# A change to a kernel

A Trainium2 kernel in raw Bass for eight cores. Each change is traced through the code before it is run; then its result is given, and at the end why.

## The inputs

From the reference program:

~~~python
kernel_name = 'mk_flamingo_gated_d1_seqx_r8_4e82dc'
~~~

The reference program's inputs, by name, type and shape, before any split over the cores:

~~~text
x: float32 [128, 64, 128]
ctx_1024: float32 [128, 64, 128]
mask_BxS2_bf1: bool [128, 64]
g_xattn: float32 [1]
g_ffn: float32 [1]
L0_xattn_gm: float32 [128]
L0_xattn_bm: float32 [128]
L0_xattn_gl: float32 [128]
L0_xattn_bl: float32 [128]
L0_xattn_Wq: float32 [128, 1024]
L0_xattn_Wk: float32 [128, 1024]
L0_xattn_Wv: float32 [128, 1024]
L0_xattn_Wo: float32 [1024, 128]
L0_ffn_U1: float32 [128, 32]
L0_ffn_V1: float32 [32, 512]
L0_ffn_b1: float32 [512]
L0_ffn_U2: float32 [512, 32]
L0_ffn_V2: float32 [32, 128]
L0_ffn_b2: float32 [128]
~~~

## The kernel

This version passes the check below. Parts that the changes do not touch are left out, as marked.

~~~python
from contextlib import ExitStack
import numpy as np
import concourse.bass as bass
from concourse import mybir
F32 = mybir.dt.float32
F32R = mybir.dt.float32r
BF16 = mybir.dt.bfloat16
U8 = mybir.dt.uint8
ALU = mybir.AluOpType
ACT = mybir.ActivationFunctionType
AX_X = mybir.AxisListType.X
NCORES = 8
P = 128
EPS = 1e-5
MASKED = 3.0e38
WARMING = 18
KEPT_WARM = 3
THIRDS = 3
FIRST = 1
GM, BM, GL, BL, G_XATTN, G_FFN, B1 = 0, 1, 2, 3, 4, 5, 6
GAMMA, BETA, B2 = 0, 1, 2
def flamingo_gated_block(
    nc: bass.Bass,
    kv_in: bass.AP,
    x_in: bass.AP,
    mask: bass.AP,
    wqT: bass.AP,
    wkT: bass.AP,
    wvT: bass.AP,
    wo: bass.AP,
    cols: bass.AP,
    rows: bass.AP,
    u1: bass.AP,
    v1: bass.AP,
    u2: bass.AP,
    v2: bass.AP,
    out: bass.AP,
):
    NG, _, GB, D = kv_in.shape
    NB = NG * GB
    F = mask.shape[0] // NB
    Q = P - F
    KV = F + Q
    NC = 2 * wqT.shape[2]
    H = 2 * NC
    DH = P // 2
    R3, DFF = v1.shape
    FC, RANK = u2.shape[1:]
    GT = GB * Q
    TG = GT // P
    HB = NC // 2
    W2 = H * Q // 2
    SCALE = float(DH) ** -0.5
    N_COLS, N_ROWS = cols.shape[1], rows.shape[1]
    assert D == P and Q == DH and W2 == 512 and 2 * GT == 512 and FC == 4 and NG == 4 and TG == 2
    assert R3 == THIRDS * RANK and FC * RANK == P
    def wait(eng, sem, count):
        if count > 0:
            eng.wait_ge(sem, count)
    with ExitStack() as stack:
        def sb(name, shape, dt=F32):
            return stack.enter_context(nc.sbuf_tensor(name, shape, dt))
        def sem(name):
            return stack.enter_context(nc.semaphore(name))
        w_qk = sb("w_qk", [P, 2, NC, D])
        w_vo = sb("w_vo", [P, 2, NC, D])
        raw = sb("raw", [P, NB, D])
        x1 = sb("x1", [P, NB // 2, D])
        kv = sb("kv", [P, 2, GB, D])
        kv_hi = sb("kv_hi", [P, 2, GB, D], F32R)
        kv_lo = sb("kv_lo", [P, 2, GB, D], F32R)
        kvT = sb("kvT", [P, 2, GB, KV])
        latT_hi = sb("latT_hi", [P, 2, GB, Q], F32R)
        latT_lo = sb("latT_lo", [P, 2, GB, Q], F32R)
        a_hi = sb("a_hi", [P, H, D], F32R)
        a_lo = sb("a_lo", [P, H, D], F32R)
        b_hi = sb("b_hi", [P, H, D], F32R)
        b_lo = sb("b_lo", [P, H, D], F32R)
        tT = sb("tT", [P, 2, GB, H, Q])
        probs = sb("probs", [P, 2, NC, KV])
        pt_hi = sb("pt_hi", [P, H * Q], F32R)
        pt_lo = sb("pt_lo", [P, H * Q], F32R)
        u_hi = sb("u_hi", [P, 2, H, GB, Q], F32R)
        u_lo = sb("u_lo", [P, 2, H, GB, Q], F32R)
        yT = sb("yT", [P, GT])
        v1_stack = sb("v1_stack", [R3, DFF], F32R)
        u1_sb = sb("u1_sb", [P, R3])
        u1_hi = sb("u1_hi", [P, R3], F32R)
        u1_lo = sb("u1_lo", [P, R3], F32R)
        u2_sb = sb("u2_sb", [P, FC, RANK])
        v2_sb = sb("v2_sb", [P, D])
        ident = sb("ident", [P, P])
        col = sb("col", [P, N_COLS])
        row = sb("row", [P, N_ROWS, D])
        b2_gated = sb("b2_gated", [P, D])
        mask_u8 = sb("mask_u8", [P, NB, F], U8)
        mask_add = sb("mask_add", [P, NB, F])
        tanh_g = sb("tanh_g", [P, 2])
        gelu_table = sb("gelu_table", [P, 1])
        var_mul = sb("var_mul", [P, 1])
        var_add = sb("var_add", [P, 1])
        kv_st = sb("kv_st", [P, 2, GB, 6])
        kv_mv = sb("kv_mv", [P, 2, GB, 2])
        kv_w = sb("kv_w", [P, 2, GB])
        kv_r = sb("kv_r", [P, 2, GB])
        x1_st = sb("x1_st", [P, 2, TG, 6])
        x1_mv = sb("x1_mv", [P, 2, TG, 2])
        x1_w = sb("x1_w", [P, 2, TG])
        x1_r = sb("x1_r", [P, 2, TG])
        minus_half = sb("minus_half", [P, GB])
        neg_max = sb("neg_max", [P, 2, NC])
        sums = sb("sums", [P, 2, NC])
        rsum = sb("rsum", [P, 2, NC])
        v1_sb = w_qk[0:R3, 1, 0:FC, :].rearrange("p c d -> p (c d)")
        gelu = w_qk[:, :, :, :].rearrange("p a (c t) d -> p a c (t d)", c=FC)
        xhat = w_vo[:, 0, :, :]
        x1_b2 = w_vo[:, 1, :, :]
        pt_first = x1[:, :, :].rearrange("p t d -> p (t d)")
        fin = raw[:, 0:NB // 2, :]
        ones = tT[:, 1, 0, 0:4, :].rearrange("p h q -> p (h q)").bitcast(BF16)
        xT_hi = a_lo[:, 0:2 * TG, :].rearrange("p (e t) d -> p e (t d)", e=2)
        xT_lo = a_lo[:, 2 * TG:4 * TG, :].rearrange("p (e t) d -> p e (t d)", e=2)
        r_stack = a_lo[0:R3, 4 * TG:6 * TG, :].rearrange("p (e t) d -> p e (t d)", e=2)
        b_sum = (raw[:, NB // 2:NB // 2 + 4, :], raw[:, NB // 2 + 4:NB // 2 + 8, :], kv[:, 1, :, :], kvT[:, 0, :, :])
        u_last = tT[:, 0, :, :, :].rearrange("p b h q -> p (b h q)").rearrange("p (h b q) -> p h b q", h=H, b=GB)
        s_sb = kv[:, 0, :, :].rearrange("p (e t) d -> p e (t d)", e=2)
        r_mid, r_end = slice(RANK, 2 * RANK), slice(2 * RANK, R3)
        def of_unit(tile, n):
            m = n // 2
            return tile[:, :, :].rearrange("p (c e) d -> p e c d", e=2)[:, n % 2, 4 * m:4 * m + 4, :]
        def tiles_of(i):
            first = TG * i if i < NG - 1 else TG * (NG - 1) + i - (NG - 1)
            return range(first, first + (TG if i < NG - 1 else 1))
        def in_pair(i):
            first = tiles_of(i)[0] % TG
            return min(i, NG - 1) % 2, slice(first, first + len(tiles_of(i)))
        def by_head(bank):
            return bank[:, :].rearrange("p (c d) -> p c d", d=D)
        bank = [stack.enter_context(nc.psum_tensor(f"bank{n}", [P, 512], F32)) for n in range(8)]
        sc_bank, tr_bank, u_bank, t_bank, y_bank = bank[0:2], bank[2:4], bank[4:6], bank[6], bank[7]
        FOLD_A = bank[0:4]
        T0_BANKS = [bank[n] for n in (4, 5, 6, 7)]
        T0_ON_ACT = (0, 2, 4, 5, 6)
        KVT_BANKS = [t_bank, tr_bank[0], y_bank, t_bank]
        FOLD_B = [bank[n] for n in (4, 5, 7, 5)]
        XT_BANKS = [t_bank, t_bank, t_bank, y_bank, y_bank]
        YN_BANKS = [t_bank, t_bank, y_bank]
        Y_LAST = bank[0:2]
        H_BANKS = [(bank[n], bank[n + 1]) for n in (2, 2, 2, 0)]
        s_bank = bank[4]
        O_BANKS = [bank[n] for n in (5, 5, 5, 5, 6)]
# ... lines 152 to 188 left out
        t_done = sem("t_done")
        t_out = sem("t_out")
        scores_done = sem("scores_done")
        masked = sem("masked")
        max_done = sem("max_done")
        exp_done = sem("exp_done")
        rsum_done = sem("rsum_done")
        probs_done = sem("probs_done")
# ... lines 197 to 206 left out
        y_last_done = sem("y_last_done")
        x1_done = sem("x1_done")
        x1_stats = sem("x1_stats")
        x1_mean_var = sem("x1_mean_var")
        x1_var = sem("x1_var")
        x1_rstd = sem("x1_rstd")
        half_done = sem("half_done")
        xhat_done = sem("xhat_done")
        x1_b2_done = sem("x1_b2_done")
        xT_done = sem("xT_done")
        xT_hi_done = sem("xT_hi_done")
        xT_lo_done = sem("xT_lo_done")
        ffn_hi_done = sem("ffn_hi_done")
        ffn_lo_done = sem("ffn_lo_done")
        r_done = sem("r_done")
        r_hi_done = sem("r_hi_done")
        r_lo_done = sem("r_lo_done")
        h_done = sem("h_done")
        s_done = sem("s_done")
        s_out = sem("s_out")
        gelu_done = sem("gelu_done")
        o_done = sem("o_done")
        fin_done = sem("fin_done")
        stored = sem("stored")
        RAW_OF = (0, 1, 2, 2)
        block = stack.enter_context(nc.Block())
        @block.sync
        def _(sp):
            sp.dma_start(raw[0:DH, 0:GB, :], kv_in[0, 0:DH, :, :]).then_inc(raw_in[0], 16)
            for n in range(2):
                pairs = slice(NC // 2 * n, NC // 2 * (n + 1))
                sp.dma_start(w_qk[:, 1, pairs, :], wkT[n]).then_inc(wqk_in[n], 16)
            sp.wait_ge(wqk_in[0], 32)
            sp.dma_start(mask_u8[:, :, :].rearrange("p b f -> p (b f)"),
                         mask.partition_broadcast(P)).then_inc(mask_in, 16)
            sp.dma_start(row[:, :, :], rows).then_inc(rows_in, 16)
            sp.dma_start(raw[:, GB:2 * GB, :], kv_in[1]).then_inc(raw_in[1], 16)
            for i, w in enumerate((wvT, wo)):
                sp.dma_start(w_vo[:, i, :, :], w).then_inc(wvo_in, 16)
            sp.dma_start(raw[:, 2 * GB:NB, :].rearrange("p (g b) d -> p g b d", b=GB),
                         kv_in[2:NG].rearrange("g p b d -> p g b d")).then_inc(raw_in[2], 16)
            sp.wait_ge(fold_a, 4)
            for dst, src in ((u1_sb[:, :], u1), (v1_sb, v1), (u2_sb[:, :, :], u2), (v2_sb[:, :], v2)):
                sp.dma_start(dst, src).then_inc(ffn_w_in, 16)
            sp.wait_ge(u_done, 2 * FIRST)
            sp.dma_start(x1[:, :, :], x_in).then_inc(x_in_done, 16)
            for i in range(NG + 1):
                tiles = slice(tiles_of(i)[0], tiles_of(i)[-1] + 1)
                sp.wait_ge(fin_done, i + 1)
                sp.dma_start(out[:, tiles, :], fin[:, tiles, :]).then_inc(stored, 16)
            sp.wait_ge(stored, 16 * (NG + 1))
        @block.tensor
        def _(pe):
            def split3(dst, w_hi, w_lo, m_hi, m_lo, first=True, last=True):
                pe.matmul(dst, w_hi, m_hi, start=first, stop=False)
                pe.matmul(dst, w_hi, m_lo, start=False, stop=False)
                return pe.matmul(dst, w_lo, m_hi, start=False, stop=last)
            def fold(dst, n, j, left, right):
                c, rows_of = 4 * (n // 2) + j, slice(DH * (n % 2), DH * (n % 2 + 1))
                return pe.matmul(dst[:, j * P:(j + 1) * P], left[rows_of, c, :], right[rows_of, c, :],
                                 start=True, stop=True)
            def kv_transposes(g):
# ... lines 269 to 275 left out
                elif g == 3:
                    pe.wait_ge(t_out, NC * (g - 1))
                for b in range(GB):
                    mm = pe.transpose(KVT_BANKS[g][:, b * P:(b + 1) * P], raw[:, GB * g + b, :], ident[:, :])
                mm.then_inc(kvT_done, 1)
            def t_pair(dst, g, p):
                for n in range(2):
                    h = 2 * p + n
                    mm = split3(dst[:, n * GT:(n + 1) * GT], a_hi[:, h, :], a_lo[:, h, :],
                                latT_hi[:, g % 2, :, :].rearrange("p b q -> p (b q)"),
                                latT_lo[:, g % 2, :, :].rearrange("p b q -> p (b q)"))
                return mm
            def t_first(p):
                if p == 0:
                    pe.wait_ge(latT_lo_done, 1)
                if p % 4 == 0:
                    pe.wait_ge(a_lo_done, p // 2 + 2)
                if p == 2:
                    pe.wait_ge(kvT_out, 2)
                elif p >= 4:
                    pe.wait_ge(t0_out_act if p % 2 == 0 else t0_out_dve, (p - 4) // 2 + 1)
                t_pair(T0_BANKS[p % 4], 0, p).then_inc(t0_done, 1)
            def scores(s, h):
                g, k = s // GB, s % GB
                if g == 0:
                    if k == 0:
                        pe.wait_ge(t0_out_act, 2 if h == 0 else len(T0_ON_ACT))
                        pe.wait_ge(t0_out_dve, 2 if h == 0 else NC - len(T0_ON_ACT))
                elif k == 0 and h == 0:
                    pe.wait_ge(t_out, NC * g)
                wait(pe, exp_done, 2 * (s - 1) + h + 1)
                for n in range(HB):
# ... lines 308 to 312 left out
            def t_beside(g, p):
                if p == 0:
# ... lines 315 to 317 left out
                    elif g == 2:
                        pe.wait_ge(t_out, NC)
                    else:
                        pe.wait_ge(kvT_out, 2 * g + 2)
                else:
                    pe.wait_ge(t_out, NC * (g - 1) + p)
                    if p == NC - 2:
                        wait(pe, x1_done, g - 2)
                t_pair(t_bank, g, p).then_inc(t_done, 1)
            def u_half(s, h):
# ... lines 328 to 335 left out
                wait(pe, u_lo_done if s <= NB - GB else u_hi_done, 2 * (s - 1) + h + 1)
                half = slice(h * W2, (h + 1) * W2)
                if s < FIRST:
                    mm = pe.matmul(u_bank[h][:, :], kv[:, 0, b, :], pt_first[:, half], start=True, stop=True)
# ... lines 340 to 342 left out
            def p_transposes(s, h):
                if s == 0 and h == 0:
                    pe.wait_ge(kvT_out, 4)
                wait(pe, pT_lo_done, 2 * (s - 1) + h + 1)
                pe.wait_ge(probs_done, 2 * s + h + 1)
                for n in range(HB):
                    mm = pe.transpose(tr_bank[h][:, n * P:(n + 1) * P], probs[:, s % 2, HB * h + n, :], ident[:, :])
                mm.then_inc(pT_done, 1)
            def y_quarter(g, c):
# ... lines 352 to 357 left out
                for h in range(H // 4 * c, H // 4 * (c + 1)):
                    mm = split3(y_bank[:, 0:GT], b_hi[:, h, :], b_lo[:, h, :],
                                u_hi[:, g % 2, h, :, :].rearrange("p b q -> p (b q)"),
                                u_lo[:, g % 2, h, :, :].rearrange("p b q -> p (b q)"),
# ... lines 362 to 364 left out
            def y_transposes(g):
                pe.wait_ge(yT_out, g + 1)
                if g == 0:
                    pe.wait_ge(t_out, NC * (g + 2) + 6)
                elif g == 1:
                    pe.wait_ge(xT_lo_done, 1)
                for t in range(TG):
                    mm = pe.transpose(YN_BANKS[g][:, t * P:(t + 1) * P], yT[:, t * P:(t + 1) * P], ident[:, :])
                mm.then_inc(y_nat, 1)
            def y_last(t, n):
                pe.wait_ge(u_hi_done, 2 * (NB - GB + 2 * (t + 1)) - 1 + n)
                if n == 0:
                    pe.wait_ge(exp_done, 2 * NB - 1 + t)
                    pe.wait_ge(b_sum_done, 4)
                for h in range(H // 2 * n, H // 2 * (n + 1)):
                    mm = pe.matmul(Y_LAST[t][:, 0:D],
                                   u_last[:, h, 2 * t:2 * t + 2, :].rearrange("p b q -> p (b q)"), b_sum[h // 4][:, h % 4, :],
                                   start=(h == 0), stop=(h == H - 1))
                if n == 1:
                    mm.then_inc(y_last_done, 1)
            def x_transposes(i):
                pe.wait_ge(xhat_done, i + 1)
                if i == 0:
                    pe.wait_ge(t_out, NC * (NG - 1))
                elif i < NG - 1:
                    pe.wait_ge(r_lo_done, i)
                elif i == NG:
                    pe.wait_ge(xT_lo_done, NG)
                for tile in tiles_of(i):
                    t = tile % TG
                    mm = pe.transpose(XT_BANKS[i][:, t * P:(t + 1) * P], xhat[:, tile, :], ident[:, :])
                mm.then_inc(xT_done, 1)
            def r_product(g):
                if g == 0:
                    pe.wait_ge(ffn_lo_done, 2)
                    pe.wait_ge(x1_done, 2)
                pe.wait_ge(xT_lo_done, g + 1 if g < NG - 1 else NG + 1)
                split3(XT_BANKS[g][0:R3, GT:2 * GT], u1_hi[:, :], u1_lo[:, :], xT_hi[:, g % 2, :],
                       xT_lo[:, g % 2, :]).then_inc(r_done, 1)
            def h_half(g, n):
                if n == 0:
                    pe.wait_ge(r_lo_done, g + 1)
                if g == 0:
                    pe.wait_ge(pT_lo_done, 2 * NB - 1 + n)
                elif g == 3:
                    pe.wait_ge(x1_done, NG + n)
                else:
                    pe.wait_ge(gelu_done, FC * (g - 1) + 2 * (n + 1))
                for i in range(2):
                    c = slice((2 * n + i) * P, (2 * n + i + 1) * P)
                    mm = pe.matmul(H_BANKS[g][n][:, i * GT:(i + 1) * GT], v1_stack[:, c], r_stack[:, g % 2, :],
                                   start=True, stop=True)
                mm.then_inc(h_done, 1)
            def s_product(g):
                pe.wait_ge(gelu_done, FC * (g + 1))
                if g == 0:
                    pe.wait_ge(u_hi_done, 2 * NB - 1)
                else:
                    pe.wait_ge(s_out, g)
                for c in range(FC):
                    mm = pe.matmul(s_bank[c * RANK:(c + 1) * RANK, 0:GT], u2_sb[:, c, :], gelu[:, g % 2, c, :],
                                   start=True, stop=True)
                mm.then_inc(s_done, 1)
            def ffn_out(i):
                pe.wait_ge(s_out, i + 1)
                if i == 0:
                    pe.wait_ge(u_hi_done, 2 * NB)
                elif i < NG:
                    pe.wait_ge(fin_done, i)
                for tile in tiles_of(i):
                    t = tile % TG
                    mm = pe.matmul(O_BANKS[i][:, t * P:(t + 1) * P], s_sb[:, in_pair(i)[0], t * P:(t + 1) * P],
                                   v2_sb[:, :], start=True, stop=True)
                mm.then_inc(o_done, 1)
            def b_fold(m):
                if m == 0:
                    pe.wait_ge(wvo_in, 32)
                    pe.wait_ge(t0_out_act, 4)
                else:
                    pe.wait_ge(b_lo_done, 2)
                    pe.wait_ge(t0_out_dve, NC - len(T0_ON_ACT))
                for j in range(4):
                    for n in (2 * m, 2 * m + 1):
                        mm = fold(FOLD_B[n], n, j, w_vo[:, 0, :, :], w_vo[:, 1, :, :])
                        if j == 3:
                            mm.then_inc(fold_b, 1)
            def a_fold(m):
                pe.wait_ge(wqk_in[m], 32)
                for j in range(4):
                    for n in (2 * m, 2 * m + 1):
                        mm = fold(FOLD_A[n], n, j, w_qk[:, 0, :, :], w_qk[:, 1, :, :])
                        if j == 3:
                            mm.then_inc(fold_a, 1)
            def keep_warm(n):
                for _ in range(n):
                    pe.matmul(y_bank[:, :], ones[:, 0:P], ones[:, :], start=True, stop=True)
# ... lines 461 to 645 left out
        def _(act):
            def kvT_rows(g):
                return KVT_BANKS[g][:, :].rearrange("p (b f) -> p b f", b=GB)
            def latents(g):
                e = g % 2
                wait(act, scores_done, 2 * GB * (g - 1))
                if g == 0:
                    act.wait_ge(cols_in, 16)
                act.wait_ge(kvT_done, g + 1)
                act.activation(latT_hi[:, e, :, :], kvT_rows(g)[:, :, F:KV], ACT.Identity, scale=col[:, GL:GL + 1],
                               bias=col[:, BL:BL + 1]).then_inc(latT_hi_done, 1)
                act.activation(kvT[:, e, :, F:KV], kvT_rows(g)[:, :, F:KV], ACT.Identity, scale=col[:, GL:GL + 1],
                               bias=col[:, BL:BL + 1]).then_inc(kvT_out, 1)
            def context(g):
                act.activation(kvT[:, g % 2, :, 0:F], kvT_rows(g)[:, :, 0:F], ACT.Identity, scale=col[:, GM:GM + 1],
                               bias=col[:, BM:BM + 1]).then_inc(kvT_out, 1)
            def a_hi_part(n):
                act.wait_ge(fold_a, n + 1)
                act.activation(of_unit(a_hi, n), by_head(FOLD_A[n]), ACT.Copy, scale=SCALE).then_inc(a_hi_done, 1)
            def t_to_sbuf(src, e, p):
                return act.activation(tT[:, e, :, 2 * p:2 * p + 2, :].rearrange("p b h q -> p h b q"),
                                      src[:, :].rearrange("p (h b q) -> p h b q", h=2, b=GB), ACT.Copy)
            def t_first(p):
                act.wait_ge(t0_done, p + 1)
                t_to_sbuf(T0_BANKS[p % 4], 0, p).then_inc(t0_out_act, 1)
            def t_beside(g, p):
                if p == 0:
                    wait(act, scores_done, 2 * GB * (g - 1))
                act.wait_ge(t_done, NC * (g - 1) + p + 1)
                t_to_sbuf(t_bank, g % 2, p).then_inc(t_out, 1)
            def exp_half(s, h):
                e = s % 2
                act.wait_ge(max_done, 2 * s + h + 1)
                wait(act, pT_done, 2 * (s - 2) + h + 1)
                for n in range(HB):
                    c = HB * h + n
                    mm = act.activation(probs[:, e, c, :], sc_bank[h][:, n * P:(n + 1) * P], ACT.Exp,
                                        bias=neg_max[:, e, c:c + 1], accum_out=sums[:, e, c:c + 1])
                mm.then_inc(exp_done, 1)
            def pt_hi_half(s, h):
                wait(act, u_done, 2 * (s - 1) + h + 1)
                act.wait_ge(pT_done, 2 * s + h + 1)
                act.activation(pt_hi[:, h * W2:(h + 1) * W2], tr_bank[h][:, :], ACT.Copy).then_inc(pT_hi_done, 1)
            def u_hi_half(s, h):
                if s == 2 * GB and h == 0:
                    act.wait_ge(y_done, 1)
                if s == NB - GB and h == 0:
                    act.wait_ge(scores_done, 2 * (NB - GB))
                act.wait_ge(u_done, 2 * s + h + 1)
                heads = slice(H // 2 * h, H // 2 * (h + 1))
                dst = u_hi[:, s // GB % 2, heads, s % GB, :] if s < NB - GB else u_last[:, heads, s % GB, :]
                act.activation(dst, u_bank[h][:, :].rearrange("p (h q) -> p h q", q=Q), ACT.Copy).then_inc(u_hi_done, 1)
            def y_to_sbuf(g):
                act.wait_ge(y_done, g + 1)
                wait(act, y_nat, g)
                act.activation(yT[:, :], y_bank[:, 0:GT], ACT.Copy).then_inc(yT_out, 1)
            def b_hi_part(n):
                act.wait_ge(fold_b, n + 1)
                act.activation(of_unit(b_hi, n), by_head(FOLD_B[n]), ACT.Copy).then_inc(b_hi_done, 1)
            def xT_hi_part(i):
                e, t = in_pair(i)
                cols_of = slice(t.start * P, t.stop * P)
                act.wait_ge(xT_done, i + 1)
                act.activation(xT_hi[:, e, cols_of], XT_BANKS[i][:, cols_of], ACT.Copy).then_inc(xT_hi_done, 1)
            def r_hi_part(g):
                act.wait_ge(r_done, g + 1)
                act.activation(r_stack[:, g % 2, :], XT_BANKS[g][0:R3, GT:2 * GT], ACT.Copy).then_inc(r_hi_done, 1)
            def load_exp_table():
                act.wait_ge(half_done, 1)
                act.activation(gelu_table[:, :], minus_half[:, 0:1], ACT.Tanh)
            def gates():
                act.wait_ge(cols_in, 16)
                act.activation(tanh_g[:, :], col[:, G_XATTN:G_FFN + 1], ACT.Tanh).then_inc(gates_done, 1)
            def load_gelu_table():
                act.activation(gelu_table[:, :], tanh_g[:, 0:1], ACT.Gelu_apprx_tanh)
            def gelu_chunk(g, c):
                if c % 2 == 0:
                    act.wait_ge(h_done, 2 * g + c // 2 + 1)
                if c == 0:
                    wait(act, s_done, g - 1)
                act.activation(gelu[:, g % 2, c, :], H_BANKS[g][c // 2][:, (c % 2) * GT:(c % 2 + 1) * GT],
                               ACT.Gelu_apprx_tanh, bias=col[:, B1 + c:B1 + c + 1]).then_inc(gelu_done, 1)
            act.dma_start(raw[DH:P, 0:GB, :], kv_in[0, DH:P, :, :]).then_inc(raw_in[0], 16)
            act.dma_start(col[:, :], cols).then_inc(cols_in, 16)
            for n in range(2):
                pairs = slice(NC // 2 * n, NC // 2 * (n + 1))
                act.dma_start(w_qk[:, 0, pairs, :], wqT[n]).then_inc(wqk_in[n], 16)
            load_exp_table()
            latents(0)
            a_hi_part(0)
            a_hi_part(1)
            a_hi_part(2)
            gates()
            a_hi_part(3)
            context(0)
            t_first(0)
            t_first(2)
            t_first(4)
            t_first(5)
# ... lines 745 to 864 left out
            u_hi_half(12, 1)
            exp_half(15, 0)
            exp_half(15, 1)
            y_to_sbuf(2)
            u_hi_half(13, 0)
            pt_hi_half(14, 0)
            pt_hi_half(14, 1)
            u_hi_half(13, 1)
            xT_hi_part(1)
            pt_hi_half(15, 0)
            pt_hi_half(15, 1)
            u_hi_half(14, 0)
            u_hi_half(14, 1)
            u_hi_half(15, 0)
            r_hi_part(1)
            u_hi_half(15, 1)
            load_gelu_table()
            gelu_chunk(0, 0)
            gelu_chunk(0, 1)
            gelu_chunk(0, 2)
            gelu_chunk(0, 3)
            gelu_chunk(1, 0)
            xT_hi_part(2)
            xT_hi_part(3)
            gelu_chunk(1, 1)
            gelu_chunk(1, 2)
            r_hi_part(2)
            xT_hi_part(4)
            gelu_chunk(1, 3)
            r_hi_part(3)
            gelu_chunk(2, 0)
            gelu_chunk(2, 1)
            gelu_chunk(2, 2)
            gelu_chunk(2, 3)
            gelu_chunk(3, 0)
            gelu_chunk(3, 1)
            gelu_chunk(3, 2)
            gelu_chunk(3, 3)
        @block.vector
        def _(dve):
            def statistics(g):
                dve.wait_ge(raw_in[RAW_OF[g]], 32 if g == 0 else 16)
                for b in range(GB):
                    mm = dve.bn_stats(kv_st[:, g % 2, b, :], raw[:, GB * g + b, :])
                mm.then_inc(ln_stats, 1)
            def mean_var(g):
                dve.wait_ge(ln_stats, g + 1)
                for b in range(GB):
                    mm = dve.bn_aggr(kv_mv[:, g % 2, b, :], kv_st[:, g % 2, b, :])
                mm.then_inc(ln_mean_var, 1)
            def variance(g):
                dve.wait_ge(ln_mean_var, g + 1)
                dve.tensor_scalar(kv_w[:, g % 2, :], kv_mv[:, g % 2, :, 1], var_mul[:, 0:1], var_add[:, 0:1],
                                  ALU.mult, ALU.add).then_inc(ln_var, 1)
            def standardise(g):
                e = g % 2
                dve.wait_ge(ln_rstd, g + 1)
                for b in range(GB):
                    mm = dve.tensor_scalar(raw[:, GB * g + b, :], raw[:, GB * g + b, :], kv_mv[:, e, b, 0:1],
                                           kv_r[:, e, b:b + 1], ALU.subtract, ALU.mult)
                mm.then_inc(z_done, 1)
            def lat_lo(g):
                dve.wait_ge(kvT_out, 2 * g + 1)
                dve.tensor_tensor(latT_lo[:, g % 2, :, :], kvT[:, g % 2, :, F:KV], latT_hi[:, g % 2, :, :].bitcast(F32),
                                  ALU.subtract).then_inc(latT_lo_done, 1)
            def a_lo_part(n):
                dve.wait_ge(a_hi_done, n + 1)
                dve.scalar_tensor_tensor(of_unit(a_lo, n), by_head(FOLD_A[n]), SCALE, of_unit(a_hi, n).bitcast(F32),
                                         ALU.mult, ALU.subtract).then_inc(a_lo_done, 1)
            def b_lo_part(n):
                dve.wait_ge(b_hi_done, n + 1)
                dve.tensor_tensor(of_unit(b_lo, n), by_head(FOLD_B[n]), of_unit(b_hi, n).bitcast(F32),
                                  ALU.subtract).then_inc(b_lo_done, 1)
            def t_first(p):
                dve.wait_ge(t0_done, p + 1)
                dve.tensor_copy(tT[:, 0, :, 2 * p:2 * p + 2, :].rearrange("p b h q -> p h b q"),
                                T0_BANKS[p % 4][:, :].rearrange("p (h b q) -> p h b q", h=2, b=GB)
                                ).then_inc(t0_out_dve, 1)
            def mask_half(s, h):
                if s == 0:
                    dve.wait_ge(mask_done, 1)
                dve.wait_ge(scores_done, 2 * s + h + 1)
                v = sc_bank[h][:, :].rearrange("p (n f) -> p n f", n=HB)[:, :, 0:F]
                dve.tensor_tensor(v, v, mask_add[:, s, :].unsqueeze(1).to_broadcast([P, HB, F]),
                                  ALU.add).then_inc(masked, 1)
            def max_half(s, h):
                dve.wait_ge(masked, 2 * s + h + 1)
                dve.tensor_reduce(neg_max[:, s % 2, HB * h:HB * (h + 1)],
                                  sc_bank[h][:, :].rearrange("p (n f) -> p n f", n=HB), AX_X, ALU.max,
                                  negate=True).then_inc(max_done, 1)
            def rsum_half(s, h):
                dve.wait_ge(exp_done, 2 * s + h + 1)
                half = slice(HB * h, HB * (h + 1))
                dve.reciprocal(rsum[:, s % 2, half], sums[:, s % 2, half]).then_inc(rsum_done, 1)
            def pt_half(s, h):
                wait(dve, u_done, 2 * (s - 1) + h + 1)
                dve.wait_ge(pT_done, 2 * s + h + 1)
                dve.tensor_copy(pt_first[:, h * W2:(h + 1) * W2], tr_bank[h][:, :]).then_inc(pT_lo_done, 1)
            def pt_lo_half(s, h):
                half = slice(h * W2, (h + 1) * W2)
                dve.wait_ge(pT_hi_done, 2 * (s - FIRST) + h + 1)
                dve.tensor_tensor(pt_lo[:, half], tr_bank[h][:, :], pt_hi[:, half].bitcast(F32),
                                  ALU.subtract).then_inc(pT_lo_done, 1)
            def u_lo_half(s, h):
                e, b, heads = s // GB % 2, s % GB, slice(H // 2 * h, H // 2 * (h + 1))
                dve.wait_ge(u_hi_done, 2 * s + h + 1)
                dve.tensor_tensor(u_lo[:, e, heads, b, :], u_bank[h][:, :].rearrange("p (h q) -> p h q", q=Q),
                                  u_hi[:, e, heads, b, :].bitcast(F32), ALU.subtract).then_inc(u_lo_done, 1)
            def add_attention(i):
                tiles = slice(tiles_of(i)[0], tiles_of(i)[-1] + 1)
                if i < NG - 1:
                    dve.wait_ge(y_nat, i + 1)
                    y = YN_BANKS[i][:, 0:GT]
                else:
                    dve.wait_ge(y_last_done, i - (NG - 1) + 1)
                    y = Y_LAST[i - (NG - 1)][:, 0:D]
                if i == 0:
                    dve.wait_ge(x_in_done, 16)
                    dve.wait_ge(gates_done, 1)
                dve.scalar_tensor_tensor(x1[:, tiles, :], y.rearrange("p (t d) -> p t d", d=D), tanh_g[:, 0:1],
                                         x1[:, tiles, :], ALU.mult, ALU.add).then_inc(x1_done, 1)
            def x1_statistics(i):
                dve.wait_ge(x1_done, i + 1)
                for tile in tiles_of(i):
                    mm = dve.bn_stats(x1_st[:, in_pair(i)[0], tile % TG, :], x1[:, tile, :])
                mm.then_inc(x1_stats, 1)
            def x1_mean(i):
                dve.wait_ge(x1_stats, i + 1)
                for tile in tiles_of(i):
                    e = in_pair(i)[0]
                    mm = dve.bn_aggr(x1_mv[:, e, tile % TG, :], x1_st[:, e, tile % TG, :])
                mm.then_inc(x1_mean_var, 1)
            def x1_variance(i):
                e, t = in_pair(i)
                dve.wait_ge(x1_mean_var, i + 1)
                dve.tensor_scalar(x1_w[:, e, t], x1_mv[:, e, t, 1], EPS, None, ALU.add).then_inc(x1_var, 1)
            def x1_normalised(i):
                dve.wait_ge(x1_rstd, i + 1)
                for tile in tiles_of(i):
                    e, t = in_pair(i)[0], tile % TG
                    mm = dve.tensor_scalar(xhat[:, tile, :], x1[:, tile, :], x1_mv[:, e, t, 0:1],
                                           x1_r[:, e, t:t + 1], ALU.subtract, ALU.mult)
                mm.then_inc(xhat_done, 1)
            def xT_lo_part(i):
                e, t = in_pair(i)
                cols_of = slice(t.start * P, t.stop * P)
                dve.wait_ge(xT_hi_done, i + 1)
                dve.tensor_tensor(xT_lo[:, e, cols_of], XT_BANKS[i][:, cols_of], xT_hi[:, e, cols_of].bitcast(F32),
                                  ALU.subtract).then_inc(xT_lo_done, 1)
            def ffn_lo():
                dve.wait_ge(ffn_hi_done, 1)
                dve.tensor_tensor(u1_lo[:, :], u1_sb[:, :], u1_hi[:, :].bitcast(F32),
                                   ALU.subtract).then_inc(ffn_lo_done, 1)
                dve.tensor_tensor(v1_stack[r_end, :], v1_sb[r_end, :], v1_stack[r_end, :].bitcast(F32),
                                   ALU.subtract).then_inc(ffn_lo_done, 1)
            def r_lo_part(g):
                dve.wait_ge(r_hi_done, g + 1)
                dve.tensor_tensor(r_stack[r_mid, g % 2, :], XT_BANKS[g][r_mid, GT:2 * GT],
                                  r_stack[r_mid, g % 2, :].bitcast(F32), ALU.subtract).then_inc(r_lo_done, 1)
            def s_to_sbuf(i):
                e, t = in_pair(i)
                cols_of = slice(t.start * P, t.stop * P)
                dve.wait_ge(s_done, min(i, NG - 1) + 1)
                wait(dve, o_done, min(i, NG - 1) - 1)
                dve.tensor_copy(s_sb[:, e, cols_of], s_bank[:, cols_of]).then_inc(s_out, 1)
            def finish(i):
                t = in_pair(i)[1]
                tiles = slice(tiles_of(i)[0], tiles_of(i)[-1] + 1)
                dve.wait_ge(o_done, i + 1)
                dve.wait_ge(x1_b2_done, min(i, NG - 1) + 1)
                o = O_BANKS[i][:, t.start * P:t.stop * P]
                dve.scalar_tensor_tensor(fin[:, tiles, :], o.rearrange("p (t d) -> p t d", d=D), tanh_g[:, 1:2],
                                         x1_b2[:, tiles, :], ALU.mult, ALU.add).then_inc(fin_done, 1)
# ... lines 1038 to 1199 left out
            rsum_half(12, 0)
            rsum_half(12, 1)
            u_lo_half(9, 1)
            mask_half(13, 1)
            max_half(13, 1)
            u_lo_half(10, 0)
            pt_lo_half(11, 0)
            pt_lo_half(11, 1)
            rsum_half(13, 0)
            mask_half(14, 0)
            max_half(14, 0)
            xT_lo_part(0)
            rsum_half(13, 1)
            u_lo_half(10, 1)
            u_lo_half(11, 0)
            pt_lo_half(12, 0)
            mask_half(14, 1)
            add_attention(1)
            x1_statistics(1)
            max_half(14, 1)
            u_lo_half(11, 1)
            pt_lo_half(12, 1)
            x1_mean(1)
            mask_half(15, 0)
            x1_variance(1)
            max_half(15, 0)
            mask_half(15, 1)
            rsum_half(14, 0)
            rsum_half(14, 1)
            max_half(15, 1)
            pt_lo_half(13, 0)
            pt_lo_half(13, 1)
            r_lo_part(0)
            rsum_half(15, 0)
            x1_normalised(1)
# ... lines 1235 to 1272 left out
        def _(pool):
            def norm_half(s, h):
                pool.wait_ge(rsum_done, 2 * s + h + 1)
                v = probs[:, s % 2, HB * h:HB * (h + 1), :]
                pool.tensor_tensor(v, v, rsum[:, s % 2, HB * h:HB * (h + 1)].unsqueeze(2).to_broadcast([P, HB, KV]),
                                   ALU.mult).then_inc(probs_done, 1)
            def scale_rows(g):
                if g == 0:
                    pool.wait_ge(rows_in, 16)
                pool.wait_ge(z_done, g + 1)
                if g == 2:
                    pool.wait_ge(u_done, 2 * FIRST)
                if g >= 2:
                    pool.wait_ge(kv_lo_done, g - 1)
                pool.tensor_tensor(kv[:, g % 2, :, :], raw[:, GB * g:GB * (g + 1), :],
                                   row[:, GAMMA:GAMMA + 1, :].to_broadcast([P, GB, D]), ALU.mult).then_inc(kv_scaled, 1)
            def shift_rows(g):
                pool.wait_ge(kv_scaled, g + 1)
                pool.tensor_tensor(kv[:, g % 2, :, :], kv[:, g % 2, :, :],
                                   row[:, BETA:BETA + 1, :].to_broadcast([P, GB, D]), ALU.add).then_inc(kv_done, 1)
            def rows_hi(g):
                pool.wait_ge(kv_done, g + 1)
                wait(pool, u_done, 2 * GB * (g - 1))
                pool.tensor_copy(kv_hi[:, g % 2, :, :], kv[:, g % 2, :, :]).then_inc(kv_hi_done, 1)
            def rows_lo(g):
                pool.wait_ge(kv_hi_done, g + 1)
                pool.tensor_tensor(kv_lo[:, g % 2, :, :], kv[:, g % 2, :, :], kv_hi[:, g % 2, :, :].bitcast(F32),
                                   ALU.subtract).then_inc(kv_lo_done, 1)
            def x1_with_b2(g):
                tiles = slice(TG * g, TG * (g + 1))
                if g == 0:
                    pool.wait_ge(b2_done, 1)
                pool.wait_ge(x1_done, g + 1 if g < NG - 1 else NG + 1)
                pool.tensor_tensor(x1_b2[:, tiles, :], x1[:, tiles, :],
                                   b2_gated[:, :].unsqueeze(1).to_broadcast([P, TG, D]), ALU.add).then_inc(x1_b2_done, 1)
            def rstd(g):
                if g == 0:
                    pool.wait_ge(half_done, 1)
                pool.wait_ge(ln_var, g + 1)
                pool.tensor_tensor(kv_r[:, g % 2, :], kv_w[:, g % 2, :], minus_half[:, :], ALU.pow).then_inc(ln_rstd, 1)
            def mask_rows():
                pool.wait_ge(mask_in, 16)
                pool.tensor_scalar(mask_add[:, :, :].rearrange("p b f -> p (b f)"),
                                   mask_u8[:, :, :].rearrange("p b f -> p (b f)"), -1.0, MASKED, ALU.add,
                                   ALU.mult).then_inc(mask_done, 1)
            def b2_gate():
                pool.wait_ge(gates_done, 1)
                pool.wait_ge(rows_in, 16)
                pool.tensor_scalar(b2_gated[:, :], row[:, B2, :], tanh_g[:, 1:2], None, ALU.mult).then_inc(b2_done, 1)
            def ffn_hi():
                pool.wait_ge(ffn_w_in, 64)
                pool.tensor_copy(u1_hi[:, :], u1_sb[:, :])
                pool.tensor_copy(v1_stack[:, :], v1_sb).then_inc(ffn_hi_done, 1)
            def x1_scale(i):
                e, t = in_pair(i)
                pool.wait_ge(x1_var, i + 1)
                pool.tensor_tensor(x1_r[:, e, t], x1_w[:, e, t], minus_half[:, t], ALU.pow).then_inc(x1_rstd, 1)
            def b_sum_part(n):
                heads = slice(4 * n, 4 * (n + 1))
                if n == 0:
                    pool.wait_ge(kvT_done, NG)
                    pool.wait_ge(kv_scaled, NG)
                    pool.wait_ge(b_lo_done, 4)
                elif n == 2:
                    pool.wait_ge(kv_lo_done, NG)
                elif n == 3:
                    pool.wait_ge(scores_done, 2 * (NB - GB))
                pool.tensor_tensor(b_sum[n], b_hi[:, heads, :].bitcast(F32), b_lo[:, heads, :].bitcast(F32),
                                   ALU.add).then_inc(b_sum_done, 1)
            pool.memset(minus_half[:, :], -0.5).then_inc(half_done, 1)
            pool.memset(ident[:, :], 0.0).then_inc(ident_zero, 1)
# ... lines 1344 to 1385 left out
            b_sum_part(1)
            rows_hi(3)
            norm_half(9, 0)
            rows_lo(2)
            rows_lo(3)
            norm_half(9, 1)
            norm_half(10, 0)
            b_sum_part(2)
            b_sum_part(3)
            norm_half(10, 1)
            x1_scale(0)
            norm_half(11, 0)
            norm_half(11, 1)
            norm_half(12, 0)
            x1_with_b2(0)
            norm_half(12, 1)
            norm_half(13, 0)
            norm_half(13, 1)
            x1_with_b2(1)
            x1_scale(1)
            norm_half(14, 0)
            norm_half(14, 1)
            norm_half(15, 0)
            norm_half(15, 1)
            x1_with_b2(2)
            x1_scale(2)
            x1_scale(3)
            x1_with_b2(3)
            x1_scale(4)
def kernel(x, ctx_1024, mask_BxS2_bf1, g_xattn, g_ffn, L0_xattn_gm, L0_xattn_bm, L0_xattn_gl, L0_xattn_bl,
           L0_xattn_Wq, L0_xattn_Wk, L0_xattn_Wv, L0_xattn_Wo, L0_ffn_U1, L0_ffn_V1, L0_ffn_b1, L0_ffn_U2,
           L0_ffn_V2, L0_ffn_b2):
    import concourse.bacc as bacc
    from concourse.bass_utils import run_bass_kernel_spmd
    x, ctx, mask = np.asarray(x), np.asarray(ctx_1024), np.asarray(mask_BxS2_bf1)
    B, Q, D = x.shape
    F = ctx.shape[1]
    NB = B // NCORES
    def by_pair_of_heads(w):
        return np.ascontiguousarray(np.asarray(w).reshape(-1, P, D).transpose(1, 0, 2))
    def in_halves(w):
        return np.ascontiguousarray(by_pair_of_heads(w).reshape(P, 2, -1, D).transpose(1, 0, 2, 3))
    def down(v, n=P):
        return np.broadcast_to(np.asarray(v).reshape(1, -1), (n, np.asarray(v).size))
    cols = np.concatenate([np.asarray(v).reshape(-1, P).T for v in (L0_xattn_gm, L0_xattn_bm, L0_xattn_gl, L0_xattn_bl)]
                          + [down(g_xattn), down(g_ffn), np.asarray(L0_ffn_b1).reshape(-1, P).T], axis=1)
    rows = np.stack([np.concatenate([down(L0_xattn_gm, F), down(L0_xattn_gl, Q)]),
                     np.concatenate([down(L0_xattn_bm, F), down(L0_xattn_bl, Q)]), down(L0_ffn_b2)], axis=1)
    u1, u2 = np.asarray(L0_ffn_U1), np.asarray(L0_ffn_U2)
    shared = {
        "wqT": in_halves(np.asarray(L0_xattn_Wq).T), "wkT": in_halves(np.asarray(L0_xattn_Wk).T),
        "wvT": by_pair_of_heads(np.asarray(L0_xattn_Wv).T), "wo": by_pair_of_heads(L0_xattn_Wo),
        "cols": np.ascontiguousarray(cols), "rows": np.ascontiguousarray(rows),
        "u1": np.tile(u1, (1, THIRDS)), "v1": np.tile(np.asarray(L0_ffn_V1), (THIRDS, 1)),
        "u2": np.ascontiguousarray(u2.reshape(-1, P, u2.shape[1]).transpose(1, 0, 2)),
        "v2": np.tile(np.asarray(L0_ffn_V2), (u2.shape[0] // P, 1)),
    }
    maps = []
    for c in range(NCORES):
        mine = slice(NB * c, NB * (c + 1))
        keys = np.concatenate([ctx[mine], x[mine]], axis=1)
        maps.append({
            "kv_in": np.ascontiguousarray(keys.reshape(-1, 4, P, D).transpose(0, 2, 1, 3)),
            "x_in": np.ascontiguousarray(x[mine].reshape(NB // 2, 2 * Q, D).transpose(1, 0, 2)),
            "mask": np.ascontiguousarray(mask[mine]).view(np.uint8).reshape(-1),
        } | shared)
    nc = bacc.Bacc("TRN2", target_bir_lowering=False)
    names = ["kv_in", "x_in", "mask", "wqT", "wkT", "wvT", "wo", "cols", "rows", "u1", "v1", "u2", "v2"]
    args = [nc.dram_tensor(n, maps[0][n].shape, mybir.dt.from_np(maps[0][n].dtype), kind="ExternalInput").ap()
            for n in names]
    out = nc.dram_tensor("out", maps[0]["x_in"].shape, F32, kind="ExternalOutput").ap()
    flamingo_gated_block(nc, *args, out)
    r = run_bass_kernel_spmd(nc, maps, core_ids=list(range(NCORES)))
    return np.concatenate([r.results[c]["out"].transpose(1, 0, 2).reshape(NB, Q, D) for c in range(NCORES)], axis=0)
~~~

## The check

Each version is built for the chip and then run in the instruction-level simulator with its race detector on. The run must end, and the outputs must be finite and agree with the reference within bounds. A version can fail by a data race, a semaphore race, a deadlock, NaN or inf, wrong values, a read of memory that it has not written, or a refusal by the build. The simulator fills memory that was never written with NaN and refuses most reads of bytes that still belong to an earlier tile.

## Change 1, to the kernel above

~~~diff
--- before.py
+++ after.py
@@ -17,7 +17,7 @@
 KEPT_WARM = 3
 THIRDS = 3
 FIRST = 1
-GM, BM, GL, BL, G_XATTN, G_FFN, B1 = 0, 1, 2, 3, 4, 5, 6
+GM, BM, GL, BL, G_XATTN, G_FFN = 0, 1, 2, 3, 4, 5
 GAMMA, BETA, B2 = 0, 1, 2
 def flamingo_gated_block(
     nc: bass.Bass,
@@ -44,7 +44,8 @@
     NC = 2 * wqT.shape[2]
     H = 2 * NC
     DH = P // 2
-    R3, DFF = v1.shape
+    RV, DFF = v1.shape
+    R3 = RV - 2
     FC, RANK = u2.shape[1:]
     GT = GB * Q
     TG = GT // P
@@ -83,7 +84,7 @@
         u_hi = sb("u_hi", [P, 2, H, GB, Q], F32R)
         u_lo = sb("u_lo", [P, 2, H, GB, Q], F32R)
         yT = sb("yT", [P, GT])
-        v1_stack = sb("v1_stack", [R3, DFF], F32R)
+        v1_stack = sb("v1_stack", [RV, DFF], F32R)
         u1_sb = sb("u1_sb", [P, R3])
         u1_hi = sb("u1_hi", [P, R3], F32R)
         u1_lo = sb("u1_lo", [P, R3], F32R)
@@ -111,7 +112,7 @@
         neg_max = sb("neg_max", [P, 2, NC])
         sums = sb("sums", [P, 2, NC])
         rsum = sb("rsum", [P, 2, NC])
-        v1_sb = w_qk[0:R3, 1, 0:FC, :].rearrange("p c d -> p (c d)")
+        v1_sb = w_qk[0:RV, 1, 0:FC, :].rearrange("p c d -> p (c d)")
         gelu = w_qk[:, :, :, :].rearrange("p a (c t) d -> p a c (t d)", c=FC)
         xhat = w_vo[:, 0, :, :]
         x1_b2 = w_vo[:, 1, :, :]
@@ -120,11 +121,11 @@
         ones = tT[:, 1, 0, 0:4, :].rearrange("p h q -> p (h q)").bitcast(BF16)
         xT_hi = a_lo[:, 0:2 * TG, :].rearrange("p (e t) d -> p e (t d)", e=2)
         xT_lo = a_lo[:, 2 * TG:4 * TG, :].rearrange("p (e t) d -> p e (t d)", e=2)
-        r_stack = a_lo[0:R3, 4 * TG:6 * TG, :].rearrange("p (e t) d -> p e (t d)", e=2)
+        r_stack = a_lo[0:RV, 4 * TG:6 * TG, :].rearrange("p (e t) d -> p e (t d)", e=2)
         b_sum = (raw[:, NB // 2:NB // 2 + 4, :], raw[:, NB // 2 + 4:NB // 2 + 8, :], kv[:, 1, :, :], kvT[:, 0, :, :])
         u_last = tT[:, 0, :, :, :].rearrange("p b h q -> p (b h q)").rearrange("p (h b q) -> p h b q", h=H, b=GB)
         s_sb = kv[:, 0, :, :].rearrange("p (e t) d -> p e (t d)", e=2)
-        r_mid, r_end = slice(RANK, 2 * RANK), slice(2 * RANK, R3)
+        r_mid, r_end = slice(RANK, 2 * RANK), slice(2 * RANK, R3 + 1)
         def of_unit(tile, n):
             m = n // 2
             return tile[:, :, :].rearrange("p (c e) d -> p e c d", e=2)[:, n % 2, 4 * m:4 * m + 4, :]
@@ -221,6 +222,7 @@
         r_done = sem("r_done")
         r_hi_done = sem("r_hi_done")
         r_lo_done = sem("r_lo_done")
+        bias_rows_done = sem("bias_rows_done")
         h_done = sem("h_done")
         s_done = sem("s_done")
         s_out = sem("s_out")
@@ -405,18 +407,19 @@
                 if n == 0:
                     pe.wait_ge(r_lo_done, g + 1)
                 if g == 0:
+                    pe.wait_ge(bias_rows_done, 1)
                     pe.wait_ge(pT_lo_done, 2 * NB - 1 + n)
                 elif g == 3:
                     pe.wait_ge(x1_done, NG + n)
                 else:
-                    pe.wait_ge(gelu_done, FC * (g - 1) + 2 * (n + 1))
+                    pe.wait_ge(gelu_done, 2 * (g - 1) + n + 1)
                 for i in range(2):
                     c = slice((2 * n + i) * P, (2 * n + i + 1) * P)
                     mm = pe.matmul(H_BANKS[g][n][:, i * GT:(i + 1) * GT], v1_stack[:, c], r_stack[:, g % 2, :],
                                    start=True, stop=True)
                 mm.then_inc(h_done, 1)
             def s_product(g):
-                pe.wait_ge(gelu_done, FC * (g + 1))
+                pe.wait_ge(gelu_done, 2 * (g + 1))
                 if g == 0:
                     pe.wait_ge(u_hi_done, 2 * NB - 1)
                 else:
@@ -709,7 +712,7 @@
                 act.activation(xT_hi[:, e, cols_of], XT_BANKS[i][:, cols_of], ACT.Copy).then_inc(xT_hi_done, 1)
             def r_hi_part(g):
                 act.wait_ge(r_done, g + 1)
-                act.activation(r_stack[:, g % 2, :], XT_BANKS[g][0:R3, GT:2 * GT], ACT.Copy).then_inc(r_hi_done, 1)
+                act.activation(r_stack[0:R3, g % 2, :], XT_BANKS[g][0:R3, GT:2 * GT], ACT.Copy).then_inc(r_hi_done, 1)
             def load_exp_table():
                 act.wait_ge(half_done, 1)
                 act.activation(gelu_table[:, :], minus_half[:, 0:1], ACT.Tanh)
@@ -718,13 +721,13 @@
                 act.activation(tanh_g[:, :], col[:, G_XATTN:G_FFN + 1], ACT.Tanh).then_inc(gates_done, 1)
             def load_gelu_table():
                 act.activation(gelu_table[:, :], tanh_g[:, 0:1], ACT.Gelu_apprx_tanh)
-            def gelu_chunk(g, c):
-                if c % 2 == 0:
-                    act.wait_ge(h_done, 2 * g + c // 2 + 1)
-                if c == 0:
+            def gelu_half(g, n):
+                act.wait_ge(h_done, 2 * g + n + 1)
+                if n == 0:
                     wait(act, s_done, g - 1)
-                act.activation(gelu[:, g % 2, c, :], H_BANKS[g][c // 2][:, (c % 2) * GT:(c % 2 + 1) * GT],
-                               ACT.Gelu_apprx_tanh, bias=col[:, B1 + c:B1 + c + 1]).then_inc(gelu_done, 1)
+                act.activation(gelu[:, g % 2, 2 * n:2 * n + 2, :],
+                               H_BANKS[g][n][:, :].rearrange("p (c t) -> p c t", c=2),
+                               ACT.Gelu_apprx_tanh).then_inc(gelu_done, 1)
             act.dma_start(raw[DH:P, 0:GB, :], kv_in[0, DH:P, :, :]).then_inc(raw_in[0], 16)
             act.dma_start(col[:, :], cols).then_inc(cols_in, 16)
             for n in range(2):
@@ -879,27 +882,19 @@
             r_hi_part(1)
             u_hi_half(15, 1)
             load_gelu_table()
-            gelu_chunk(0, 0)
-            gelu_chunk(0, 1)
-            gelu_chunk(0, 2)
-            gelu_chunk(0, 3)
-            gelu_chunk(1, 0)
+            gelu_half(0, 0)
+            gelu_half(0, 1)
             xT_hi_part(2)
             xT_hi_part(3)
-            gelu_chunk(1, 1)
-            gelu_chunk(1, 2)
+            gelu_half(1, 0)
             r_hi_part(2)
             xT_hi_part(4)
-            gelu_chunk(1, 3)
+            gelu_half(1, 1)
             r_hi_part(3)
-            gelu_chunk(2, 0)
-            gelu_chunk(2, 1)
-            gelu_chunk(2, 2)
-            gelu_chunk(2, 3)
-            gelu_chunk(3, 0)
-            gelu_chunk(3, 1)
-            gelu_chunk(3, 2)
-            gelu_chunk(3, 3)
+            gelu_half(2, 0)
+            gelu_half(2, 1)
+            gelu_half(3, 0)
+            gelu_half(3, 1)
         @block.vector
         def _(dve):
             def statistics(g):
@@ -1011,6 +1006,9 @@
                 dve.wait_ge(xT_hi_done, i + 1)
                 dve.tensor_tensor(xT_lo[:, e, cols_of], XT_BANKS[i][:, cols_of], xT_hi[:, e, cols_of].bitcast(F32),
                                   ALU.subtract).then_inc(xT_lo_done, 1)
+            def bias_rows():
+                dve.wait_ge(t_out, NC * (NG - 1))
+                dve.memset(r_stack[R3:RV, :, :].bitcast(F32), 1.0).then_inc(bias_rows_done, 1)
             def ffn_lo():
                 dve.wait_ge(ffn_hi_done, 1)
                 dve.tensor_tensor(u1_lo[:, :], u1_sb[:, :], u1_hi[:, :].bitcast(F32),
@@ -1214,6 +1212,7 @@
             u_lo_half(11, 0)
             pt_lo_half(12, 0)
             mask_half(14, 1)
+            bias_rows()
             add_attention(1)
             x1_statistics(1)
             max_half(14, 1)
@@ -1428,7 +1427,7 @@
     def down(v, n=P):
         return np.broadcast_to(np.asarray(v).reshape(1, -1), (n, np.asarray(v).size))
     cols = np.concatenate([np.asarray(v).reshape(-1, P).T for v in (L0_xattn_gm, L0_xattn_bm, L0_xattn_gl, L0_xattn_bl)]
-                          + [down(g_xattn), down(g_ffn), np.asarray(L0_ffn_b1).reshape(-1, P).T], axis=1)
+                          + [down(g_xattn), down(g_ffn)], axis=1)
     rows = np.stack([np.concatenate([down(L0_xattn_gm, F), down(L0_xattn_gl, Q)]),
                      np.concatenate([down(L0_xattn_bm, F), down(L0_xattn_bl, Q)]), down(L0_ffn_b2)], axis=1)
     u1, u2 = np.asarray(L0_ffn_U1), np.asarray(L0_ffn_U2)
@@ -1436,7 +1435,7 @@
         "wqT": in_halves(np.asarray(L0_xattn_Wq).T), "wkT": in_halves(np.asarray(L0_xattn_Wk).T),
         "wvT": by_pair_of_heads(np.asarray(L0_xattn_Wv).T), "wo": by_pair_of_heads(L0_xattn_Wo),
         "cols": np.ascontiguousarray(cols), "rows": np.ascontiguousarray(rows),
-        "u1": np.tile(u1, (1, THIRDS)), "v1": np.tile(np.asarray(L0_ffn_V1), (THIRDS, 1)),
+        "u1": np.tile(u1, (1, THIRDS)), "v1": np.concatenate([np.asarray(L0_ffn_V1)] * THIRDS + [np.asarray(L0_ffn_b1).reshape(1, -1)] * 2),
         "u2": np.ascontiguousarray(u2.reshape(-1, P, u2.shape[1]).transpose(1, 0, 2)),
         "v2": np.tile(np.asarray(L0_ffn_V2), (u2.shape[0] // P, 1)),
     }
~~~

### Trace

1. The hunks in order.
- `B1` goes; `cols` falls to six columns.
- `RV, DFF = v1.shape`, `R3 = RV - 2`. `FC * RANK == P` with FC 4 gives RANK 32, R3 96, RV 98.
- `v1_stack`, `v1_sb` and `r_stack` get 98 partitions.
- `r_end` becomes 64:97.
- New semaphore `bias_rows_done`; `h_half` at g 0 waits for it.
- `gelu_done` is counted in halves, in `h_half` and `s_product`.
- `r_hi_part` writes rows 0:96 only.
- `gelu_chunk` becomes `gelu_half`, over a whole bank, without bias; the ACT call list is redrawn.
- `bias_rows` on VectorE writes 1.0 to `r_stack` rows 96:98.
- Host: `b1` leaves `cols`; two `b1` rows end `v1`.

2. Host shapes. `cols` holds gm, bm, gl, bl (one column each, D = P) and the two gates: indices 0 to 5. `col[:, G_XATTN:G_FFN + 1]` reads 4:6, the gates. `v1` is 3×32 + 2 rows of 512, so [98, 512]. `u1` is tiled to 96 columns, equal to `sb("u1_sb", [P, R3])`. The assert `R3 == THIRDS * RANK` gives 96 = 96.

3. Who writes `v1_stack` rows 96 and 97? The DMA of `v1` fills `v1_sb` with 98 rows, after `sp.wait_ge(fold_a, 4)`; the four increments sit on the last matmul of each fold unit, and matmuls finish in program order, so every read of `w_qk` is over. `ffn_hi` waits for `ffn_w_in` 64 (four DMAs × 16) and copies all 98 rows. `ffn_lo` then replaces rows 64:97 by `v1_sb` minus the rounded value. The result is 0:64 high, 64:96 low, 96 low part of b1, 97 high part of b1. With ones on both rows the matmul adds low + high = b1 once. The two extra rows are not a double bias.

4. Operand legality of `ffn_lo`. Both SBUF inputs and the output start at partition 64 and cover 33 partitions, ending at 96. Both inputs start in the same quadrant, so this is not the two-quadrant instruction of the Trainium skill's page on VectorE perf modes.

5. Does the memset hit live `a_lo` data? `r_stack` covers heads 8 to 11 of `a_lo`. Their last readers are the `t_pair` calls of group 3. H is 16, NC is 8. `bias_rows` waits for `t_out` ≥ NC * (NG - 1) = 24, one increment for each of the 8 pairs of groups 1, 2 and 3. Each follows `act.wait_ge(t_done, ...)`, and `t_done` rides on the last matmul of its pair, so 24 means all reads finished. Group 0 lies earlier in PE order. The older VectorE writes by `a_lo_part` reach the memset through `a_lo_done`, PE, `t_done` and `t_out`. Closed by that wait.

6. Could that wait block VectorE? In its list `xT_lo_part(0)` stands before `bias_rows`; it needs `xT_hi_done` 1, hence `xT_done` 1, and `x_transposes(0)` itself waits for `t_out` 24. The new wait is thus already met on arrival. `h_half(0, 0)` waits for `bias_rows_done` 1 and `r_lo_done` 1; `r_lo_part(0)` comes after `bias_rows` on VectorE. No new cycle.

7. Do the ones survive? `r_hi_part(g)` writes 0:96, `r_lo_part` writes 32:64, and xT_hi and xT_lo use heads 0 to 7. Both values of e are set by the one memset, a [2, 2, 256] pattern, starting at partition 96. h_half for g 0 to 3 reads 0:98 from e 0, 1, 0, 1. `h_half(0, *)` has the wait, and later groups follow it in PE order if the left-out call list keeps the groups in order.

8. The contraction: `v1_stack[:, c]` is [98, 128], `r_stack[:, g % 2, :]` is [98, 256], output [128, 256], half a bank. Both operands start at partition 0 and K is 98 ≤ 128.

9. The dtype of the memset. It writes through `.bitcast(F32)` while the matmul reads F32R. The value 1.0 has an empty mantissa, so rounding changes nothing. Would the build want every producer of an F32R operand to write F32R? Every other printed producer of an F32R matmul operand writes F32R; this is the only one that does not. The Trainium skill does not say that such a rule exists. This remains a risk not decided by the printed lines.

10. `gelu_half` first trip, (0, 0): waits `h_done` 1, which rides on the second matmul of the half, so all 512 columns of bank 2 are written. Source view is [128, 2, 256], destination `gelu[:, 0, 0:2, :]` is [128, 2, 256]. Middle, (1, 1): `h_done` 4, bank 3. Last, (3, 1): `h_done` 8, bank 1, chunks 2:4 of e 1. The increments total 8.

11. PE counts. `h_half(1, 0)` reuses bank 2 and waits 2*0 + 0 + 1 = 1, `gelu_half(0, 0)`. `h_half(1, 1)` waits 2. `h_half(2, 0)` waits 3 and (2, 1) waits 4, the reads of groups 1's banks. `h_half(3, n)` uses banks 0 and 1 behind `x1_done` 4 and 5. `s_product(g)` waits 2, 4, 6, 8: all halves of its group. No bank is rewritten under a reader.

12. Reuse of gelu storage. `gelu_half(2, 0)` waits for `s_done` 1 before writing e 0, and `gelu_half(3, 0)` for 2 before e 1. `gelu_half(1, 0)` overwrites `v1_sb`. Its `h_done` 3 follows `r_product(0)`, which waits for `ffn_lo_done` 2, itself behind `ffn_hi_done`. Both readers are over.

13. The ACT list. `r_hi_part(2)` overwrites e 0 read by `h_half(0, *)`; just before, `gelu_half(1, 0)` waited for `h_done` 3, which covers both halves of group 0. The weaker count than the former 4 suffices. `r_hi_part(3)` overwrites e 1; `gelu_half(1, 1)` waited for 4. `xT_hi_part(2)` follows `r_hi_part(0)`, and `xT_hi_part(3)` follows `r_hi_part(1)`, so `r_product` 0 and 1 have read.

14. Deadlock by the new order? The old list had (1, 1) before `r_hi_part(2)` and (1, 3) after `xT_hi_part(4)`. The halves complete at those same places, so `h_half(2, 0)`, `h_half(2, 1)` and `s_product(1)` are released no later. ACT's waits before `xT_hi_part(2)` and `r_hi_part(2)` only became weaker. PE's own call order is left out; it had to respect the older, stronger list.

15. Dropping the bias removes a read of `col`; no wait goes with it. `load_gelu_table` uses the same function with the default bias. Per partition, `v1_stack` keeps its 2 KiB.

16. Weighing: counts, overlays and arithmetic all close. The riskiest new access is the write of `r_stack[R3:RV]` over `a_lo`, closed by `dve.wait_ge(t_out, NC * (NG - 1))` before it and `pe.wait_ge(bias_rows_done, 1)` after it. The remaining doubt is a build check on the F32 producer of step 9. The forecast is a pass.

Verdict before the run: it passes the check (chance of passing: 66 in 100).

### Result

The version passed the check. It also gave the right result on a Trainium2 chip.

## Why change 1 passed

A near version failed with a data race:

~~~text
RaceCondition: Serialization hazard (Pool instruction with Q7 core 6 writing SBUF partitions 96-111 then Pool instruction with Q7 core 0 writing SBUF partitions 96-111): the earlier instruction is Pool instruction #65 and engine Pool is only synchronized with Pool instructions through #61 when the current instruction issues; two Q7 cores both reading, or both writing, the same 16 SBUF partitions at the same time can corrupt data and hang the Pool engine (seen on trn2 hardware). Make the Pool engine wait for the earlier instruction's completion before it issues the current one.
Earlier instruction:
[cut]
~~~

From that version to this one:

~~~diff
--- before.py
+++ after.py
@@ -1007,4 +1007,7 @@
                 dve.tensor_tensor(xT_lo[:, e, cols_of], XT_BANKS[i][:, cols_of], xT_hi[:, e, cols_of].bitcast(F32),
                                   ALU.subtract).then_inc(xT_lo_done, 1)
+            def bias_rows():
+                dve.wait_ge(t_out, NC * (NG - 1))
+                dve.memset(r_stack[R3:RV, :, :].bitcast(F32), 1.0).then_inc(bias_rows_done, 1)
             def ffn_lo():
                 dve.wait_ge(ffn_hi_done, 1)
@@ -1210,4 +1213,5 @@
             pt_lo_half(12, 0)
             mask_half(14, 1)
+            bias_rows()
             add_attention(1)
             x1_statistics(1)
@@ -1319,7 +1323,4 @@
                 pool.tensor_copy(u1_hi[:, :], u1_sb[:, :])
                 pool.tensor_copy(v1_stack[:, :], v1_sb).then_inc(ffn_hi_done, 1)
-            def bias_rows():
-                pool.wait_ge(t_out, NC * (NG - 1))
-                pool.memset(r_stack[R3:RV, :, :].bitcast(F32), 1.0).then_inc(bias_rows_done, 1)
             def x1_scale(i):
                 e, t = in_pair(i)
@@ -1399,5 +1400,4 @@
             norm_half(12, 1)
             norm_half(13, 0)
-            bias_rows()
             norm_half(13, 1)
             x1_with_b2(1)
~~~

The place most easily broken is the write of 1.0 to `r_stack[R3:RV, :, :]`, an operand that starts at partition 96 and overlays `a_lo`. `dve.wait_ge(t_out, NC * (NG - 1))` puts it after the last `t_pair` reads (24 increments). `r_hi_part` writes only rows `0:R3`, and `pe.wait_ge(bias_rows_done, 1)` puts it before the first `h_half`. `gelu_done` in halves gives 2 per group, which is what `h_half` and `s_product` now count.

The engine also matters. The near version made this memset on Pool, between `norm_half(13, 0)` and `norm_half(13, 1)`. Cores are counted from the operand's start partition, so core 0 serves a memset that starts at 96, while core 6 serves partitions 96-111 of a `norm_half` that starts at 0. The earlier instruction, #65, is likely `norm_half(13, 0)`. Pool was synchronised only through #61, and the wait on `t_out` does not cover Pool's own previous instruction. The tensors differ, yet two cores write the same 16 partitions.

The rule comes from the message, with the settled core mapping. `dve.memset(r_stack[R3:RV, :, :].bitcast(F32), 1.0)` takes the write off the Q7 cores, so the pair is gone. The message calls the hazard real on trn2; the near version on a chip is not run.

The trace in hindsight. The forecast was right. Steps 5 to 7 decided it: the `t_out` count of 24, the absence of a cycle, and the ones surviving `r_hi_part`. Steps 10 to 14 close the halved semaphore counts. 

Step 7 rests on PE's left-out call order for later groups, and step 14 infers that order from the older list. Step 13 uses the place of `r_hi_part(0)`, whose call is left out, though the `h_done` wait of `gelu_half(0, 0)` already implies it. The result settles the doubt of step 9: the build accepts this F32 memset for the F32R operand. The trace did not ask why the memset sits on VectorE, which is what separates this version from the near one.

To carry over. When a small write with a start partition other than 0 is added, check its engine. On Pool, map the Q7 cores from that start and look for a wait on the preceding Pool instruction that touches the same 16 partitions, even in another tensor.
